# A change to a kernel

A Trainium2 kernel in Tile for eight cores. Each change is traced through the code before it is run; then its result is given, and at the end why.

## The inputs

From the reference program:

~~~python
kernel_name = 'mk_perceiver_d1_seqx_r2_0ef1a9'
~~~

The reference program's inputs, by name, type and shape, before any split over the cores:

~~~text
x: bfloat16 [1, 512, 512]
ctx_1024: bfloat16 [1, 8192, 512]
L0_xattn_Wq: bfloat16 [512, 512]
L0_xattn_bq: bfloat16 [512]
L0_xattn_Wk: bfloat16 [512, 512]
L0_xattn_bk: bfloat16 [512]
L0_xattn_Wv: bfloat16 [512, 512]
L0_xattn_bv: bfloat16 [512]
L0_xattn_We: bfloat16 [512, 512]
L0_xattn_be: bfloat16 [512]
L0_attn_W_qkva: bfloat16 [1536, 512]
L0_attn_gamma: bfloat16 [512]
L0_ffn_gate_w: bfloat16 [16, 512]
L0_ffn_w1: bfloat16 [16, 512, 512]
L0_ffn_w2: bfloat16 [16, 512, 512]
L0_ffn_shared_gu: bfloat16 [1024, 512]
L0_ffn_shared_down: bfloat16 [512, 512]
~~~

## The kernel

This version passes the check below.

~~~python
import concourse.bass as bass
import concourse.tile as tile
from concourse import mybir
BF = mybir.dt.bfloat16
F32 = mybir.dt.float32
I32 = mybir.dt.int32
ACT = mybir.ActivationFunctionType
ALU = mybir.AluOpType
AX = mybir.AxisListType
GROUPS = [list(range(8))]
SCALE = 1.0 / (32.0 ** 0.5)
LN_EPS = 1e-5
BIG = 1e26
MAGIC = float(0x5F3759DF)
TINY = LN_EPS * 1e-24 / 512.0
def input_shard_spec():
    every = ("core_a", "core_b", "hbm")
    return {
        "ctx_1024": (None, every, None),
        "L0_ffn_w1": (every, None, None),
        "L0_ffn_w2": (every, None, None),
    }
def kernel(tc, ins, outs):
    nc = tc.nc
    out = outs[0]
    pid = nc.partition_id()
    with tc.sbuf_pool(name="sb", bufs=1) as sb, \
            tc.psum_pool(name="ps", bufs=1, reuse_waits="tile") as psp, \
            tc.sbuf_pool(name="pp", bufs=6) as pp, \
            tc.manual_schedule():
        kept = {}
        def T(shape, dt, name):
            key = (name, *shape)
            if key not in kept:
                kept[key] = sb.tile(shape, dt, name=name)
            return kept[key]
        names = [0]
        def bank(b, shape=(128, 512)):
            names[0] += 1
            return psp.tile(list(shape), F32, name=f"b{names[0]}", offset=b * 2048)
        ring = [7]
        turn = [0]
        def ps_tile():
            turn[0] += 1
            return bank(ring[turn[0] % len(ring)])
        x = ins["x"][0]
        ctx = ins["ctx_1024"][0]
        xt = [T([128, 2, 512], BF, f"xt{c}") for c in range(2)]
        ctxT = [T([128, 4, 512], BF, f"ctxT{h}") for h in range(2)]
        wq = T([128, 4, 512], BF, "wq")
        wk = T([128, 4, 512], BF, "wk")
        wv = T([128, 4, 512], BF, "wv")
        we = T([128, 4, 512], BF, "we")
        w1T = [T([128, 4, 512], BF, f"w1T{e}") for e in range(2)]
        w2T = [T([128, 4, 512], BF, f"w2T{e}") for e in range(2)]
        wqg = T([128, 4, 1536], BF, "wqkvaT")
        guT = T([128, 4, 1024], BF, "guT")
        dnT = T([128, 4, 512], BF, "dnT")
        gwT = T([128, 4, 16], BF, "gwT")
        def wslice(key, lo, hi):
            return ins[key][:, lo:hi].rearrange("(k p) e -> p k e", p=128)
        def xload(c):
            nc.sync.dma_start(out=xt[c][:], in_=x[c * 256:(c + 1) * 256, :].rearrange("(q p) d -> p q d", p=128))
        xload(0)
        xload(1)
        nc.scalar.dma_start(out=wk[:, :, 0:128], in_=wslice("L0_xattn_Wk", 0, 128))
        nc.sync.dma_start_transpose(out=ctxT[0][:], in_=ctx[0:512, :])
        nc.scalar.dma_start(out=wv[:, :, 0:128], in_=wslice("L0_xattn_Wv", 0, 128))
        nc.scalar.preload_act_table_set("natural_log_exp_and_others")
        nc.sync.dma_start(out=wq[:, :, 0:128], in_=wslice("L0_xattn_Wq", 0, 128))
        nc.sync.dma_start_transpose(out=ctxT[1][:], in_=ctx[512:1024, :])
        for w, key in ((wq, "L0_xattn_Wq"), (wk, "L0_xattn_Wk"), (wv, "L0_xattn_Wv")):
            nc.sync.dma_start(out=w[:, :, 128:512], in_=wslice(key, 128, 512))
        nc.sync.dma_start(out=we[:], in_=wslice("L0_xattn_We", 0, 512))
        nc.sync.dma_start_transpose(out=wqg[:], in_=ins["L0_attn_W_qkva"][:, :])
        nc.sync.dma_start_transpose(out=gwT[:], in_=ins["L0_ffn_gate_w"][:, :])
        nc.sync.dma_start_transpose(out=guT[:], in_=ins["L0_ffn_shared_gu"][:, :])
        for e in range(2):
            nc.sync.dma_start_transpose(out=w1T[e][:], in_=ins["L0_ffn_w1"][e])
        nc.sync.dma_start_transpose(out=dnT[:], in_=ins["L0_ffn_shared_down"][:, :])
        for e in range(2):
            nc.sync.dma_start_transpose(out=w2T[e][:], in_=ins["L0_ffn_w2"][e])
        identb = T([128, 128], BF, "identb")
        nc.gpsimd.memset(identb[:], 1.0)
        nc.gpsimd.affine_select(out=identb[:], in_=identb[:], pattern=[[-1, 128]], compare_op=ALU.is_equal,
                                fill=0.0, base=0, channel_multiplier=1)
        braw = T([20, 128], BF, "braw")
        for i, key in enumerate(("L0_xattn_bk", "L0_xattn_bq", "L0_xattn_be", "L0_attn_gamma", "L0_xattn_bv")):
            nc.gpsimd.dma_start(out=braw[4 * i:4 * i + 4, :], in_=ins[key][:].rearrange("(k p) -> k p", p=128))
        bcol = T([128, 20], F32, "bcol")
        bk, bq, be, gam = (bcol[:, 4 * i:4 * i + 4] for i in range(4))
        bvh = T([128, 4], BF, "bvh")
        be2 = T([128, 4], F32, "be2")
        ones = T([128, 128], BF, "ones")
        nc.vector.memset(ones[:], 1.0 / 512.0)
        kT = T([128, 4, 1024], BF, "kT")
        qT = [T([128, 4, 256], BF, f"qT{c}") for c in range(2)]
        vaug = T([128, 8, 16, 33], BF, "vaug")
        nc.vector.memset(vaug[:, :, :, 32:33], 1.0)
        carry = [T([128, 4, 17], F32, f"carry{c}") for c in range(2)]
        nc.vector.memset(carry[0][:], 0.0)
        sel2 = T([128, 2, 32], BF, "sel2")
        nc.gpsimd.memset(sel2[:], 0.0)
        sel = sel2[:, 0, 0:16]
        own = T([128, 16], BF, "own")
        nc.gpsimd.tensor_copy(own[:], identb[:, bass.ds(pid * 16, 16)])
        def make_sel():
            self32 = T([128, 16], F32, "self32")
            nc.vector.tensor_reduce(out=self32[:], in_=identb[:].rearrange("p (r a) -> p a r", a=16), axis=AX.X, op=ALU.add)
            nc.vector.tensor_copy(sel, self32[:])
            nc.vector.tensor_copy(sel2[:, 1, 16:32], self32[:])
        epsb = T([128, 1], F32, "epsb")
        nc.vector.memset(epsb[:], LN_EPS)
        def warm(n, t):
            for i in range(n):
                nc.tensor.matmul(t[:, 0:128], lhsT=ones[:], rhs=ones[:], start=True, stop=True)
        def bc(ap, n=4):
            return ap.unsqueeze(1).to_broadcast([128, n, ap.shape[-1]])
        def rsqrt(out_, v, n, tag, eng=nc.vector):
            t = T([128, n], F32, "nr" + tag)
            eng.tensor_scalar(out=out_.bitcast(I32), in0=v.bitcast(I32), scalar1=-0.5, scalar2=MAGIC,
                              op0=ALU.mult, op1=ALU.add)
            for _ in range(2):
                eng.tensor_tensor(out=t[:], in0=out_, in1=out_, op=ALU.mult)
                if eng is nc.vector:
                    eng.scalar_tensor_tensor(out=t[:], in0=t[:], scalar=-0.5, in1=v, op0=ALU.mult, op1=ALU.mult)
                    eng.scalar_tensor_tensor(out=out_, in0=t[:], scalar=1.5, in1=out_, op0=ALU.add, op1=ALU.mult)
                else:
                    eng.tensor_tensor(out=t[:], in0=t[:], in1=v, op=ALU.mult)
                    eng.tensor_scalar(out=t[:], in0=t[:], scalar1=-0.5, scalar2=1.5, op0=ALU.mult, op1=ALU.add)
                    eng.tensor_tensor(out=out_, in0=out_, in1=t[:], op=ALU.mult)
        def biases(t):
            nc.tensor.matmul(t[:, 0:20], lhsT=braw[:], rhs=identb[0:20, 0:20], start=True, stop=True)
            nc.vector.tensor_copy(bcol[:], t[:, 0:20])
            nc.vector.tensor_copy(bvh[:], bcol[:, 16:20])
        xn0 = [T([128, 2, 512], BF, f"xn0_{c}") for c in range(2)]
        xc = [T([128, 4, 256], BF, f"xc{c}") for c in range(2)]
        mv = [T([128, 2, 2], F32, f"mv{c}") for c in range(2)]
        rstd = [T([128, 2], F32, f"rstd{c}") for c in range(2)]
        def x_stats(c, q):
            st = T([128, 2, 6], F32, f"bn{c}")
            nc.vector.bn_stats(out=st[:, q, :], in_=xt[c][:, q, :])
            nc.vector.bn_aggr(out=mv[c][:, q, :], in_=st[:, q, :])
        def x_rstd(c):
            nc.scalar.activation(rstd[c][:], mv[c][:, :, 1], ACT.Ln, bias=epsb[:])
            nc.scalar.activation(rstd[c][:], rstd[c][:], ACT.Exp, scale=-0.5)
        def x_norm(c):
            for q in range(2):
                nc.vector.tensor_scalar(out=xn0[c][:, q, :], in0=xt[c][:, q, :], scalar1=mv[c][:, q, 0:1],
                                        scalar2=rstd[c][:, q:q + 1], op0=ALU.subtract, op1=ALU.mult)
        def x_turn(c, half, t, eng="dve"):
            for i in range(2):
                m = 2 * half + i
                for q in range(2):
                    nc.tensor.matmul(t[:, i * 256 + q * 128:i * 256 + (q + 1) * 128], lhsT=xn0[c][:, q, m * 128:(m + 1) * 128],
                                     rhs=identb[:], start=(i == 0 and q == 0), stop=(i == 1 and q == 1))
            dst = xc[c][:, 2 * half:2 * half + 2, :].rearrange("p m t -> p (m t)")
            if eng == "act":
                nc.scalar.activation(dst, t, ACT.Identity)
            else:
                nc.vector.tensor_copy(dst, t)
        def q_proj(pairs, t):
            for i, (c, g) in enumerate(pairs):
                for k in range(4):
                    nc.tensor.matmul(t[:, i * 256:(i + 1) * 256], lhsT=wq[:, k, g * 128:(g + 1) * 128], rhs=xc[c][:, k, :],
                                     start=(i == 0 and k == 0), stop=(i == len(pairs) - 1 and k == 3))
            for i, (c, g) in enumerate(pairs):
                nc.vector.tensor_scalar(out=qT[c][:, g, :], in0=t[:, i * 256:(i + 1) * 256], scalar1=bq[:, g:g + 1], scalar2=None,
                                        op0=ALU.add)
        def k_proj(g, h, t, eng="dve"):
            for k in range(4):
                nc.tensor.matmul(t, lhsT=wk[:, k, g * 128:(g + 1) * 128], rhs=ctxT[h][:, k, :], start=(k == 0), stop=(k == 3))
            dst = kT[:, g, h * 512:(h + 1) * 512]
            if eng == "act":
                nc.scalar.activation(dst, t, ACT.Identity, bias=bk[:, g:g + 1])
            else:
                nc.vector.tensor_scalar(out=dst, in0=t, scalar1=bk[:, g:g + 1], scalar2=None, op0=ALU.add)
        def v_proj(g, h, t):
            for i in range(4):
                for k in range(4):
                    nc.tensor.matmul(t[:, i * 128:(i + 1) * 128], lhsT=ctxT[h][:, k, i * 128:(i + 1) * 128],
                                     rhs=wv[:, k, g * 128:(g + 1) * 128], start=(i == 0 and k == 0), stop=(i == 3 and k == 3))
            nc.vector.tensor_copy(vaug[:, 4 * h:4 * h + 4, 4 * g:4 * g + 4, 0:32],
                                  t.rearrange("p (i h e) -> p i h e", i=4, h=4))
        r1 = [[T([128, 2, 2, 128], BF, f"r1_{c}_{g}") for g in range(4)] for c in range(2)]
        r2 = [T([128, 8, 16], F32, f"r2_{c}") for c in range(2)]
        r3 = [T([128, 8, 4, 32], BF, f"r3_{c}") for c in range(2)]
        rw = [T([128, 2, 16], F32, f"rw_{c}") for c in range(2)]
        r4 = [[T([128, 512], BF, f"r4_{c}_{q}") for q in range(2)] for c in range(2)]
        r5 = [[T([128, 512], BF, f"r5_{c}_{q}") for q in range(2)] for c in range(2)]
        every = [t for c in range(2) for t in (*r1[c], r2[c], r3[c], rw[c], *r4[c], *r5[c])]
        def scores(i, c, g, ktp, safe=False):
            ts = [bank(2 * ((2 * i + pr) % 3), (128, 2, 2, 256)) for pr in range(2)]
            for kt in range(2):
                for pr in range(2):
                    for hh in range(2):
                        j = 2 * pr + hh
                        ko = (2 * ktp + kt) * 128
                        nc.tensor.matmul(ts[pr][:, hh, kt, :], lhsT=kT[32 * j:32 * j + 32, g, ko:ko + 128],
                                         rhs=qT[c][32 * j:32 * j + 32, g, :], start=not safe or kt == 0, stop=not safe)
            if safe:
                for j in range(4):
                    for kt in range(2):
                        nc.tensor.matmul(ts[j // 2][:, j % 2, kt, :], lhsT=pick[32 * j:32 * j + 32, 4 * g + j, :],
                                         rhs=mT[c][32 * j:32 * j + 32, :],
                                         start=False, stop=kt == 1)
            ps = []
            for pr in range(2):
                p = pp.tile([128, 2, 2, 256], BF, name="P")
                nc.scalar.activation(p[:], ts[pr][:], ACT.Exp, scale=SCALE)
                ps.append(p)
            return ps
        def av(g, ktp, pr, p, acc):
            for kt in range(2):
                for hh in range(2):
                    j = 2 * pr + hh
                    for qc in range(2):
                        first = ktp == 0 and pr == 0 and kt == 0 and hh == 0 and qc == 0
                        last = ktp == 3 and pr == 1 and kt == 1 and hh == 1 and qc == 1
                        nc.tensor.matmul(acc[:, qc, j, :], lhsT=p[:, hh, kt, qc * 128:(qc + 1) * 128],
                                         rhs=vaug[:, 2 * ktp + kt, 4 * g + j, :], start=first, stop=last)
        def finish_group(c, g, acc, cc, sems):
            ob = T([128, 2, 2, 128], BF, f"ob{c}_{g}")
            nc.vector.tensor_copy(ob[:, :, 0, :].rearrange("p q (h e) -> p q h e", e=32), acc[:, :, :, 0:32])
            dst = ob[:, :, 1, :].rearrange("p q (h e) -> p q h e", e=32)
            if (c, g) == (1, 3):
                nc.scalar.activation(dst, acc[:, :, :, 32:33].to_broadcast([128, 2, 4, 32]), ACT.Identity)
            else:
                sb4 = T([128, 2, 4, 1], BF, f"sb4_{c}_{g}")
                nc.vector.tensor_copy(sb4[:], acc[:, :, :, 32:33])
                nc.gpsimd.tensor_copy(dst, sb4[:].to_broadcast([128, 2, 4, 32]))
            inc = cc.remote_dma_broadcast_einops(
                r1[c][g][:].rearrange("p q v e -> p (q v e)"), ob[:].rearrange("p q v e -> p (q v e)"),
                remote_sem=sems[g], rearrange="R (S a) f -> S (R a) f")
            cc.wait_inc(sems[g], inc, acquire=[r1[c][g][:]])
        an = [T([128, 4, 32], BF, f"an{c}") for c in range(2)]
        u = [T([128, 4, 32], F32, f"u{c}") for c in range(2)]
        def merge(c, gs):
            n = len(gs)
            po = ps_tile()
            for i, g in enumerate(gs):
                r = r1[c][g]
                for v in range(2):
                    for q in range(2):
                        o = (v * n + i) * 32 + 16 * q
                        nc.tensor.matmul(po[:, o:o + 16], lhsT=r[:, q, v, :], rhs=sel,
                                         start=(i == 0 and q == 0 and v == 0), stop=(i == n - 1 and q == 1 and v == 1))
            w = n * 32
            rs = T([128, w], F32, f"rS{c}_{gs[0]}")
            sl = slice(gs[0], gs[-1] + 1)
            nc.vector.reciprocal(rs[:], po[:, w:2 * w])
            nc.vector.tensor_tensor(out=an[c][:, sl, :].rearrange("p g t -> p (g t)"), in0=po[:, 0:w], in1=rs[:], op=ALU.mult)
            nc.vector.tensor_tensor(out=u[c][:, sl, :].rearrange("p g t -> p (g t)"), in0=po[:, w:2 * w], in1=rs[:], op=ALU.max)
        xb = [T([128, 4, 2, 16], F32, f"xb{c}") for c in range(2)]
        xbc = [T([128, 4, 32], F32, f"xbc{c}") for c in range(2)]
        xbh = T([128, 4, 2, 32], BF, "xbh")
        wem = T([128, 4, 128], BF, "wem")
        def own_x(t):
            for m in range(4):
                for k in range(4):
                    nc.tensor.matmul(t[:, 256 + m:257 + m], lhsT=we[:, k, m * 128:(m + 1) * 128], rhs=bvh[:, k:k + 1],
                                     start=(m == 0 and k == 0), stop=False)
            for c in range(2):
                for m in range(4):
                    for q in range(2):
                        o = ((c * 4 + m) * 2 + q) * 16
                        nc.tensor.matmul(t[:, o:o + 16], lhsT=xt[c][:, q, m * 128:(m + 1) * 128], rhs=own[:],
                                         start=False, stop=(o == 240))
            nc.vector.tensor_tensor(out=be2[:], in0=t[:, 256:260], in1=be, op=ALU.add)
            for c in range(2):
                nc.vector.tensor_tensor(out=xb[c][:].rearrange("p m q a -> p m (q a)"),
                                        in0=t[:, c * 128:(c + 1) * 128].rearrange("p (m s) -> p m s", m=4),
                                        in1=be2[:].unsqueeze(2).to_broadcast([128, 4, 32]), op=ALU.add)
                nc.vector.tensor_copy(xbh[:, :, c, :], xb[c][:].rearrange("p m q a -> p m (q a)"))
        def centre_x(t):
            for m in range(4):
                nc.tensor.matmul(t[:, 0:64], lhsT=ones[:], rhs=xbh[:, m].rearrange("p c t -> p (c t)"), start=(m == 0), stop=(m == 3))
            for c in range(2):
                nc.vector.tensor_tensor(out=xbc[c][:], in0=xb[c][:].rearrange("p m q a -> p m (q a)"),
                                        in1=bc(t[:, c * 32:(c + 1) * 32]), op=ALU.subtract)
        def we_mean(g):
            s = T([128, 1], F32, f"wes{g}")
            nc.vector.tensor_reduce(out=s[:], in_=we[:, g, :], axis=AX.X, op=ALU.add)
            nc.vector.tensor_scalar(out=wem[:, g, :], in0=s[:].to_broadcast([128, 128]), scalar1=-1.0 / 512.0, scalar2=None,
                                    op0=ALU.mult)
        eps2 = {}
        for tag, val in (("a", TINY * 2.0 ** 42), ("f", LN_EPS)):
            eps2[tag] = T([128, 1], F32, "eps2" + tag)
            nc.vector.memset(eps2[tag][:], val)
        ln21 = T([128, 1], F32, "ln21")
        nc.vector.memset(ln21[:], 21.0 * 0.6931471805599453)
        def silu2(h, hid, n):
            t = pp.tile([128, 512], F32, name="s")
            nc.scalar.activation(t[:, 0:n], h, ACT.Tanh, scale=0.5)
            nc.vector.scalar_tensor_tensor(out=hid, in0=t[:, 0:n], scalar=1.0, in1=h, op0=ALU.add, op1=ALU.mult)
        def out_proj(c, gs, xp, first, last):
            for g in gs:
                for m in range(4):
                    wm = we[:, g, m * 128:(m + 1) * 128]
                    a = an[c][:, g, :]
                    nc.tensor.matmul(xp[:, m * 32:(m + 1) * 32], lhsT=wm, rhs=a, start=(first and g == gs[0] and m == 0), stop=False)
                    nc.tensor.matmul(xp[:, m * 32:(m + 1) * 32], lhsT=wem[:, g, :], rhs=a, start=False, stop=(last and m == 3 and g == gs[-1]))
        def out_plain(c, xq):
            for g in range(4):
                for m in range(4):
                    nc.tensor.matmul(xq[:, m * 32:(m + 1) * 32], lhsT=we[:, g, m * 128:(m + 1) * 128], rhs=an[c][:, g, :],
                                     start=(g == 0 and m == 0), stop=(g == 3 and m == 3))
        X = [{}, {}]
        def v3(ap):
            return ap.rearrange("p (m t) -> p m t", m=4)
        def inv_std(c, tag, st):
            rs = T([128, 32], F32, f"rs{tag}{c}")
            if c == 0:
                v = T([128, 32], F32, f"v{tag}{c}")
                nc.vector.tensor_scalar(out=v[:], in0=st[:, 0:32], scalar1=0.0 if tag == "a" else LN_EPS, scalar2=TINY,
                                        op0=ALU.add, op1=ALU.max)
                rsqrt(rs[:], v[:], 32, f"{tag}{c}")
            else:
                up = 2.0 ** 42 if tag == "a" else 1.0
                nc.scalar.activation(rs[:], st[:, 0:32], ACT.Ln, scale=up, bias=eps2[tag][:])
                nc.scalar.activation(rs[:], rs[:], ACT.Exp, scale=-0.5, bias=ln21[:] if tag == "a" else 0.0)
                nc.scalar.preload_act_table_set("exp_and_others")
            return rs
        def square_mean(c, tag, d):
            sq = T([128, 4, 32], BF, f"sq{tag}{c}")
            nc.vector.tensor_tensor(out=sq[:], in0=d[:], in1=d[:], op=ALU.mult)
            X[c]["sq" + tag] = sq
        def mean_mm(src):
            st = ps_tile()
            for m in range(4):
                nc.tensor.matmul(st[:, 0:32], lhsT=ones[:], rhs=src[:, m], start=(m == 0), stop=(m == 3))
            return st
        def s1_first(c, gs):
            X[c]["xp"] = ps_tile()
            out_proj(c, gs, X[c]["xp"], True, gs[-1] == 3)
        def s1_last(c):
            d = X[c]["d"] = T([128, 4, 32], F32, f"d{c}")
            nc.vector.tensor_tensor(out=d[:], in0=v3(X[c]["xp"][:, 0:128]), in1=xbc[c][:], op=ALU.add)
            square_mean(c, "a", d)
        def s2(c):
            d = X[c]["d"]
            st = mean_mm(X[c]["sqa"])
            rs = inv_std(c, "a", st)
            xn = X[c]["xn"] = T([128, 4, 32], BF, f"xn{c}")
            nc.vector.scalar_tensor_tensor(out=xn[:], in0=bc(rs[:]), scalar=TINY ** -0.5, in1=d[:], op0=ALU.min, op1=ALU.mult)
        def s2_x1(c):
            x1 = X[c]["x1"] = T([128, 4, 32], F32, f"x1_{c}")
            xq = ps_tile()
            out_plain(c, xq)
            nc.vector.tensor_tensor(out=x1[:], in0=v3(xq[:, 0:128]), in1=xb[c][:].rearrange("p m q a -> p m (q a)"), op=ALU.add)
        def s3(c, cc, sems):
            xn, x1 = X[c]["xn"], X[c]["x1"]
            if len(ring) > 2:
                ha, hv, hq = (ps_tile()[:, 0:128] for _ in range(3))
            else:
                hp = ps_tile()
                ha, hv, hq = (hp[:, i * 128:(i + 1) * 128] for i in range(3))
            for j, (h, e0) in enumerate(((ha, 8), (hv, 4), (hq, 0))):
                for i in range(4):
                    for k in range(4):
                        lone = len(ring) > 2
                        nc.tensor.matmul(h[:, i * 32:(i + 1) * 32], lhsT=wqg[:, k, (e0 + i) * 128:(e0 + i + 1) * 128], rhs=xn[:, k, :],
                                         start=(i == 0 and k == 0 and (lone or j == 0)),
                                         stop=(i == 3 and k == 3 and (lone or j == 2)))
            tz = T([128, 4, 2, 16], F32, f"tz{c}")
            a, a0 = az[c], a0z[c]
            ypl = T([128, 2, 128], F32, f"ypl{c}")
            pl, yl = ypl[:, 0, :], ypl[:, 1, :]
            nc.scalar.activation(tz[:].rearrange("p m q t -> p (m q t)"), ha, ACT.Tanh, scale=0.5)
            tv = tz[:].rearrange("p m q t -> p (m q) t")
            nc.vector.tensor_scalar(out=a[:, :, 1:16], in0=tv[:, :, 1:16], scalar1=0.5, scalar2=0.5, op0=ALU.mult, op1=ALU.add)
            nc.vector.tensor_scalar(out=a0[:, :, 0:1], in0=tv[:, :, 0:1], scalar1=0.5, scalar2=0.5, op0=ALU.mult, op1=ALU.add)
            a2 = a[:].rearrange("p s t -> p (s t)")
            nc.vector.tensor_tensor_scan(out=yl, data0=a2, data1=hv,
                                         initial=0.0, op0=ALU.mult, op1=ALU.add)
            nc.vector.tensor_tensor_scan(out=pl, data0=a2, data1=a0[:].rearrange("p s t -> p (s t)"),
                                         initial=0.0, op0=ALU.mult, op1=ALU.add)
            cy = T([128, 16], F32, f"cy{c}")
            nc.vector.tensor_copy(cy[:], ypl[:].rearrange("p v (s t) -> p (v s) t", t=16)[:, :, 15])
            inc = cc.remote_dma_broadcast_einops(r2[c][:], cy[:], remote_sem=sems[4], repeat="R p f -> S p R f")
            cc.wait_inc(sems[4], inc, acquire=[r2[c][:]])
            nc.vector.tensor_tensor(out=yl, in0=yl, in1=hq, op=ALU.mult)
            nc.vector.tensor_tensor(out=pl, in0=pl, in1=hq, op=ALU.mult)
            nc.vector.tensor_tensor(out=yl, in0=yl, in1=x1[:].rearrange("p m t -> p (m t)"), op=ALU.add)
            X[c]["pl"], X[c]["yl"] = pl, yl
            if c == 1:
                nc.vector.tensor_copy(yaz[1][:, :, 0], carry[0][:, :, 16])
        def s4(c):
            pa, ya = paz[c], yaz[c]
            rr = r2[c][:].rearrange("p r (v m q) -> p v m q r", v=2, m=4, q=2)
            nc.vector.tensor_copy(pa[:, :, 1:17].rearrange("p m (q r) -> p m q r", q=2), rr[:, 0])
            nc.vector.tensor_copy(ya[:, :, 1:17].rearrange("p m (q r) -> p m q r", q=2), rr[:, 1])
            nc.vector.tensor_tensor_scan(out=carry[c][:].rearrange("p m s -> p (m s)"),
                                         data0=pa[:].rearrange("p m s -> p (m s)"),
                                         data1=ya[:].rearrange("p m s -> p (m s)"),
                                         initial=0.0, op0=ALU.mult, op1=ALU.add)
            x2 = X[c]["x2"] = T([128, 4, 32], F32, f"x2_{c}")
            mine = carry[c][:, :, 0:16].rearrange("p m (q r) -> p m q r", q=2)[:, :, :, bass.ds(pid, 1)]
            nc.vector.tensor_tensor(out=x2[:].rearrange("p m (q t) -> p m q t", q=2),
                                    in0=X[c]["pl"].rearrange("p (m q t) -> p m q t", m=4, q=2),
                                    in1=mine.to_broadcast([128, 4, 2, 16]), op=ALU.mult)
            yl = v3(X[c]["yl"])
            x2h = X[c]["x2h"] = T([128, 4, 32], BF, f"x2h{c}")
            nc.vector.tensor_tensor(out=x2h[:], in0=x2[:], in1=yl, op=ALU.add)
            nc.vector.tensor_tensor(out=x2[:], in0=x2[:], in1=yl, op=ALU.add)
        def s5(c):
            x2 = X[c]["x2"]
            mt = mean_mm(X[c]["x2h"])
            d3 = X[c]["d3"] = T([128, 4, 32], F32, f"d{c}")
            nc.vector.tensor_tensor(out=d3[:], in0=x2[:], in1=bc(mt[:, 0:32]), op=ALU.subtract)
            square_mean(c, "f", d3)
            x2l = X[c]["x2l"] = T([128, 4, 32], BF, f"x2l{c}")
            nc.gpsimd.tensor_tensor(out=x2l[:], in0=x2[:], in1=X[c]["x2h"][:], op=ALU.subtract)
        def s6(c, cc, sems, between=lambda: None):
            d3 = X[c]["d3"]
            st = mean_mm(X[c]["sqf"])
            between()
            rs = inv_std(c, "f", st)
            xf = X[c]["xf"] = T([128, 4, 32], F32, f"xf{c}")
            xh = X[c]["xh"] = T([128, 4, 32], BF, f"xh{c}")
            nc.vector.tensor_tensor(out=xh[:], in0=d3[:], in1=bc(rs[:]), op=ALU.mult)
            inc = cc.remote_dma_broadcast_einops(r3[c][:].rearrange("p r m t -> p r (m t)"), xh[:].rearrange("p m t -> p (m t)"),
                                                 remote_sem=sems[5], repeat="R p f -> S p R f")
            cc.wait_inc(sems[5], inc, acquire=[r3[c][:]])
            nc.vector.tensor_tensor(out=xf[:], in0=d3[:], in1=bc(rs[:]), op=ALU.mult)
        def s7_router(c):
            xf = X[c]["xf"]
            lg = ps_tile()
            for k in range(4):
                nc.tensor.matmul(lg[0:32, 0:16], lhsT=xf[:, k, :], rhs=gwf[:, k, :], start=(k == 0), stop=(k == 3))
            t8 = T([32, 8], F32, f"t8{c}")
            lgs = T([32, 16], F32, f"lgs{c}")
            nc.vector.tensor_copy(lgs[:], lg[0:32, 0:16])
            nc.vector.max(out=t8[:], in_=lgs[:])
            nm = T([32, 1], F32, f"nm{c}")
            nc.vector.tensor_scalar(out=nm[:], in0=t8[:, 0:1], scalar1=-1.0, scalar2=None, op0=ALU.mult)
            ex = T([32, 16], F32, f"ex{c}")
            nc.scalar.activation(ex[:], lgs[:], ACT.Exp, bias=nm[:])
            X[c]["router"] = lgs, t8, ex
        def s7_weights(c, cc, sems):
            lgs, t8, ex = X[c]["router"]
            wt = T([32, 16], F32, f"wt{c}")
            ws = T([32, 1], F32, f"ws{c}")
            nc.vector.scalar_tensor_tensor(out=wt[:], in0=lgs[:], scalar=t8[:, 3:4], in1=ex[:], op0=ALU.is_ge, op1=ALU.mult)
            nc.vector.tensor_reduce(out=ws[:], in_=wt[:], axis=AX.X, op=ALU.add)
            nc.vector.reciprocal(ws[:], ws[:])
            nc.vector.tensor_scalar(out=wt[:], in0=wt[:], scalar1=ws[:, 0:1], scalar2=0.5, op0=ALU.mult, op1=ALU.mult)
            inc = cc.remote_dma_broadcast_einops(rw[c][:], wt[:], remote_sem=sems[6], repeat="R (q a) f -> S (R a) q f",
                                                 sizes={"a": 16})
            cc.wait_inc(sems[6], inc, acquire=[rw[c][:]])
        def s7_shared(c):
            xh = X[c]["xh"]
            gp = ps_tile()
            for i in range(8):
                for k in range(4):
                    nc.tensor.matmul(gp[:, i * 32:(i + 1) * 32], lhsT=guT[:, k, i * 128:(i + 1) * 128], rhs=xh[:, k, :],
                                     start=(i == 0 and k == 0), stop=(i == 7 and k == 3))
            sg = T([128, 128], F32, f"sg{c}")
            sh = X[c]["sh"] = T([128, 4, 32], BF, f"sh{c}")
            silu2(gp[:, 0:128], sg[:], 128)
            nc.vector.scalar_tensor_tensor(out=sh[:].rearrange("p m t -> p (m t)"), in0=sg[:], scalar=0.5, in1=gp[:, 128:256],
                                           op0=ALU.mult, op1=ALU.mult)
        def s8(c, n):
            e, i2 = divmod(n, 2)
            if n == 0:
                X[c]["hid"] = T([128, 2, 4, 256], BF, f"hid{c}")
            h = ps_tile()
            for i in range(2):
                for k in range(4):
                    io = (2 * i2 + i) * 128
                    nc.tensor.matmul(h[:, i * 256:(i + 1) * 256], lhsT=w1T[e][:, k, io:io + 128],
                                     rhs=r3[c][:, :, k, :].rearrange("p r (q a) -> p q r a", a=16),
                                     start=(i == 0 and k == 0), stop=(i == 1 and k == 3))
            t = pp.tile([128, 512], F32, name="s")
            nc.scalar.activation(t[:], h[:], ACT.Tanh, scale=0.5)
            X[c]["h", n] = t, h
        def s8_hid(c, n):
            e, i2 = divmod(n, 2)
            t, h = X[c]["h", n]
            nc.vector.scalar_tensor_tensor(out=X[c]["hid"][:, e, 2 * i2:2 * i2 + 2].rearrange("p i t -> p (i t)"), in0=t[:],
                                           scalar=1.0, in1=h[:], op0=ALU.add, op1=ALU.mult)
        def s9(c, q, e):
            if "wmy" not in X[c]:
                wmy = X[c]["wmy"] = T([128, 2, 2], F32, f"wmy{c}")
                nc.vector.tensor_copy(wmy[:], rw[c][:, :, bass.ds(pid * 2, 2)])
            wmy, hid = X[c]["wmy"], X[c]["hid"]
            o = X[c]["o", q, e] = ps_tile()
            for i in range(4):
                nc.tensor.matmul(o[:], lhsT=hid[:, e, i, 128 * q:128 * q + 128], rhs=w2T[e][:, i, :],
                                 start=(i == 0), stop=(i == 3))
            if e == 0:
                o0 = X[c]["o0", q] = pp.tile([128, 512], F32, name="s")
                nc.scalar.activation(o0[:], o[:], ACT.Identity, scale=wmy[:, q, 0:1])
        def s9_send(c, q, cc, sems):
            pt = T([128, 512], BF, f"pt{c}_{q}")
            nc.vector.scalar_tensor_tensor(out=pt[:], in0=X[c]["o", q, 1][:], scalar=X[c]["wmy"][:, q, 1:2],
                                           in1=X[c]["o0", q][:], op0=ALU.mult, op1=ALU.add)
            inc = cc.remote_dma_broadcast_einops(r4[c][q][:], pt[:], remote_sem=sems[7 + q], rearrange="R (S a) f -> S (R a) f")
            cc.wait_inc(sems[7 + q], inc, acquire=[r4[c][q][:]])
        def s10(c):
            fp = ps_tile()
            for i in range(4):
                nc.tensor.matmul(fp[0:32, :], lhsT=X[c]["sh"][:, i, :], rhs=dnT[:, i, :], start=(i == 0), stop=False)
            for m in range(4):
                for part in ("x2h", "x2l"):
                    nc.tensor.matmul(fp[0:32, m * 128:(m + 1) * 128], lhsT=X[c][part][:, m, :], rhs=identb[:],
                                     start=False, stop=(m == 3 and part == "x2l"))
            res = X[c]["res"] = T([32, 512], F32, f"res{c}")
            nc.scalar.activation(res[:], fp[0:32, :], ACT.Identity)
        def s11(c, q, cc, sems):
            fp = ps_tile()
            fo = T([32, 512], BF, f"fo{c}_{q}")
            nc.tensor.matmul(fp[0:32, :], lhsT=sel2[:, q, :], rhs=r4[c][q][:], start=True, stop=True)
            nc.vector.tensor_tensor(out=fo[:], in0=fp[0:32, :], in1=X[c]["res"][:], op=ALU.add)
            inc = cc.remote_dma_broadcast_einops(r5[c][q][:], fo[16 * q:16 * q + 16, :], remote_sem=sems[9 + q], repeat="R a f -> S (R a) f")
            cc.wait_inc(sems[9 + q], inc, acquire=[r5[c][q][:]])
            nc.sync.dma_start(out=out[0, c * 256 + q * 128:c * 256 + (q + 1) * 128, :], in_=r5[c][q][:])
        okb = [T([128, 128], BF, f"ok{c}") for c in range(2)]
        cnt = T([128, 1], F32, "cnt")
        rc = T([128, 8], F32, "rc")
        flag = T([128, 1], I32, "flag")
        def guard(c):
            nc.gpsimd.tensor_scalar(out=okb[c][:], in0=u[c][:].rearrange("p g t -> p (g t)"), scalar1=BIG, scalar2=None,
                                    op0=ALU.is_le)
        def guard_send(cc, sem):
            t = ps_tile()
            for c in range(2):
                nc.tensor.matmul(t[:, 0:128], lhsT=ones[:], rhs=okb[c][:], start=c == 0, stop=c == 1)
            junk = T([128, 128], F32, "junk")
            nc.scalar.activation(junk[:], t[:, 0:128], ACT.Identity, accum_out=cnt[:])
            inc = cc.remote_dma_broadcast_einops(rc[:].unsqueeze(2), cnt[:], remote_sem=sem, repeat="R p f -> S p R f")
            cc.wait_inc(sem, inc, acquire=[rc[:]])
        def guard_read():
            n = 8
            while n > 1:
                n //= 2
                nc.gpsimd.tensor_tensor(out=rc[:, 0:n], in0=rc[:, 0:n], in1=rc[:, n:2 * n], op=ALU.add)
            nc.gpsimd.tensor_scalar(out=flag[:], in0=rc[:, 0:1], scalar1=511.9, scalar2=None, op0=ALU.is_lt)
        def row_max(cc, sem):
            mx = T([128, 4, 16], F32, "mx")
            gm = T([128, 64], F32, "gm")
            m2 = T([128, 2], F32, "m2")
            hl = T([128, 4, 4, 2, 16], BF, "hl")
            for cq in range(4):
                c, qc = divmod(cq, 2)
                for hd in range(16):
                    g, j = divmod(hd, 4)
                    for h in range(2):
                        t = ps_tile()
                        nc.tensor.matmul(t[:], lhsT=qT[c][32 * j:32 * j + 32, g, qc * 128:(qc + 1) * 128],
                                         rhs=kT[32 * j:32 * j + 32, g, h * 512:(h + 1) * 512], start=True, stop=True)
                        nc.vector.tensor_reduce(out=m2[:, h:h + 1], in_=t[:], axis=AX.X, op=ALU.max)
                    nc.vector.tensor_tensor(out=mx[:, cq, hd:hd + 1], in0=m2[:, 0:1], in1=m2[:, 1:2], op=ALU.max)
            inc = cc.remote_dma_broadcast_einops(rm[:], mx[:].rearrange("p c h -> p (c h)"), remote_sem=sem,
                                                 repeat="R p f -> S p R f")
            cc.wait_inc(sem, inc, acquire=[rm[:]])
            nc.vector.tensor_reduce(out=gm[:], in_=rm[:].rearrange("p r f -> p f r"), axis=AX.X, op=ALU.max)
            g3 = gm[:].rearrange("p (c h) -> p c h", c=4)
            for j in range(4):
                nc.vector.tensor_copy(hl[:, :, j, 0, :], g3)
                nc.vector.tensor_tensor(out=hl[:, :, j, 1, :], in0=g3, in1=hl[:, :, j, 0, :], op=ALU.subtract)
            for cq in range(4):
                c, qc = divmod(cq, 2)
                t = ps_tile()
                nc.tensor.matmul(t[:, 0:128], lhsT=hl[:, cq].rearrange("p j v h -> p (j v h)"), rhs=identb[:], start=True, stop=True)
                nc.vector.tensor_copy(mT[c][:, qc * 128:(qc + 1) * 128], t[:, 0:128])
            nc.vector.tensor_scalar(out=pick, in0=sel.unsqueeze(2).to_broadcast([128, 16, 128]), scalar1=-1.0, scalar2=None,
                                    op0=ALU.mult)
        rm = T([128, 8, 64], F32, "rm")
        mT = [T([128, 256], BF, f"mT{c}") for c in range(2)]
        pick = wq[:].rearrange("p k (h e) -> p (k h) e", e=128)
        gwf = T([128, 4, 16], F32, "gwf")
        az, a0z, paz, yaz = ([T(sh, F32, f"{n}{c}") for c in range(2)] for n, sh in
                             (("az", [128, 8, 16]), ("a0z", [128, 8, 16]), ("paz", [128, 4, 17]), ("yaz", [128, 4, 17])))
        for t in (*az, *a0z, *paz, *yaz):
            nc.gpsimd.memset(t[:], 0.0)
        extras = []
        done = set()
        extras = []
        done = {("q", 0, 0), ("k", 0, 0), *(("q", 1, g) for g in range(1, 4))}
        def ex(key, fn, *args):
            extras.append((key, lambda: fn(*args, ps_tile()[:])))
        def pop():
            key, fn = extras.pop(0)
            fn()
            done.add(key)
        def need(*key):
            while key not in done:
                pop()
        ex(("v", 0, 0), v_proj, 0, 0)
        ex(("k", 0, 1), k_proj, 0, 1)
        ex(("v", 0, 1), v_proj, 0, 1)
        ex(("q", 1, 0), q_proj, [(1, 0)])
        for g in range(1, 4):
            ex(("q", 0, g), q_proj, [(0, g), (1, g)])
            for h in range(2):
                ex(("k", g, h), k_proj, g, h)
                ex(("v", g, h), v_proj, g, h)
        ex(("own",), own_x)
        ex(("centre",), centre_x)
        order = [(0, 0), (1, 0), (0, 1), (1, 1), (0, 2), (0, 3), (1, 2), (1, 3)]
        steps = [(c, g, ktp) for c, g in order for ktp in range(4)]
        wt_ = bank(6)
        x_stats(0, 0)
        x_stats(0, 1)
        x_rstd(0)
        x_stats(1, 0)
        x_norm(0)
        x_stats(1, 1)
        warm(55, wt_)
        x_turn(0, 0, bank(0)[:])
        x_turn(0, 1, bank(1)[:], eng="act")
        x_rstd(1)
        biases(bank(2))
        k_proj(0, 0, bank(4)[:], eng="act")
        x_norm(1)
        q_proj([(0, 0)], bank(3))
        x_turn(1, 0, bank(5)[:])
        x_turn(1, 1, bank(4)[:])
        for k in range(4):
            nc.gpsimd.tensor_scalar(out=wqg[:, k, :], in0=wqg[:, k, :], scalar1=gam[:, k:k + 1], scalar2=None, op0=ALU.mult)
        nc.gpsimd.tensor_copy(gwf[:], gwT[:])
        with tc.collective(replica_groups=GROUPS, shared_outs=[t[:] for t in (rc, *every)], sems=23) as cc:
            sems = [cc.sems[0:11], cc.sems[11:22]]
            P = {}
            acc = {}
            def do_av(i, pr):
                c, g, ktp = steps[i]
                need("v", g, ktp // 2)
                if (c, g) not in acc:
                    acc[c, g] = bank(6, (128, 2, 4, 33))
                av(g, ktp, pr, P[i][pr], acc[c, g])
                if ktp == 3 and pr == 1:
                    finish_group(c, g, acc[c, g], cc, sems[c])
            s0, s1 = sems
            plan = [
                (53, lambda: merge(0, [0, 1, 2, 3])),
                (54, lambda: (s1_first(0, [0, 1, 2, 3]), s1_last(0))),
                (55, lambda: s2(0)),
                (56, lambda: s2_x1(0)),
                (57, lambda: s3(0, cc, s0)),
                (60, lambda: merge(1, [0, 1])),
                (61, lambda: s4(0)),
                (62, lambda: s5(0)),
                (63, lambda: s6(0, cc, s0)),
            ]
            dve = {8: make_sel, 10: lambda: we_mean(0), 12: lambda: we_mean(1), 14: lambda: we_mean(2), 15: lambda: we_mean(3),
                   }
            n = len(steps)
            before, after = (1, 1, 1), (0, 0, 0)
            ring[:] = [6]
            for i in range(n + 1):
                if i < n:
                    c, g, ktp = steps[i]
                    need("q", c, g)
                    need("k", g, ktp // 2)
                    P[i] = scores(i, c, g, ktp)
                if i >= 2:
                    do_av(i - 2, 1)
                def slot(s):
                    if extras:
                        if s:
                            pop()
                    else:
                        while plan and plan[0][0] <= 2 * i + s and i < n:
                            plan.pop(0)[1]()
                early = i >= 1 and steps[i - 1][2] == 0
                if i < 3:
                    for _ in range(before[i]):
                        pop()
                else:
                    slot(early)
                if i == 0:
                    ring[:] = [7]
                if i == 3:
                    nc.scalar.preload_act_table_set("exp_and_others")
                if i >= 1:
                    do_av(i - 1, 0)
                if i < 3:
                    for _ in range(after[i]):
                        pop()
                else:
                    slot(not early)
                if i in dve:
                    dve[i]()
            do_av(n - 1, 1)
            assert not plan and not extras
            ring[:] = [0, 1, 2, 3, 4, 5]
            turn[0] = -1
            s7_shared(0)
            merge(1, [2])
            s1_first(1, [0, 1, 2])
            s7_router(0)
            guard(0)
            s8(0, 0)
            nc.scalar.preload_act_table_set("natural_log_exp_and_others")
            s7_weights(0, cc, s0)
            s8_hid(0, 0)
            merge(1, [3])
            out_proj(1, [3], X[1]["xp"], False, True)
            s1_last(1)
            s2(1)
            s2_x1(1)
            s3(1, cc, s1)
            s8(0, 1)
            s8(0, 2)
            s8_hid(0, 1)
            s8_hid(0, 2)
            s8(0, 3)
            nc.scalar.preload_act_table_set("natural_log_exp_and_others")
            guard(1)
            s10(0)
            guard_send(cc, cc.sems[22])
            s4(1)
            s8_hid(0, 3)
            s9(0, 0, 0)
            s5(1)
            s9(0, 0, 1)
            s9_send(0, 0, cc, s0)
            s6(1, cc, s1, lambda: s9(0, 1, 0))
            s7_shared(1)
            s7_router(1)
            s9(0, 1, 1)
            s9_send(0, 1, cc, s0)
            guard_read()
            s8(1, 0)
            s8_hid(1, 0)
            s7_weights(1, cc, s1)
            s8(1, 1)
            s8_hid(1, 1)
            s11(0, 0, cc, s0)
            s8(1, 2)
            s8_hid(1, 2)
            s8(1, 3)
            s11(0, 1, cc, s0)
            s8_hid(1, 3)
            s9(1, 0, 0)
            s9(1, 1, 0)
            s9(1, 0, 1)
            s9_send(1, 0, cc, s1)
            s9(1, 1, 1)
            s9_send(1, 1, cc, s1)
            s10(1)
            s11(1, 0, cc, s1)
            s11(1, 1, cc, s1)
        redo = nc.values_load(flag[0:1, 0:1], min_val=0, max_val=1, skip_runtime_bounds_check_because="a comparison's result")
        with tc.If(redo > 0):
            with tc.collective(replica_groups=GROUPS, shared_outs=[t[:] for t in (rm, *every)], sems=23) as cc:
                sems = [cc.sems[0:11], cc.sems[11:22]]
                ring[:] = [7]
                row_max(cc, cc.sems[22])
                for c in range(2):
                    sm = sems[c]
                    X[c] = {}
                    for g in range(4):
                        ac = bank(6, (128, 2, 4, 33))
                        for ktp in range(4):
                            ps = scores(ktp, c, g, ktp, safe=True)
                            for pr in range(2):
                                av(g, ktp, pr, ps[pr], ac)
                        finish_group(c, g, ac, cc, sm)
                    ring[:] = [0, 1, 2, 3, 4, 5]
                    merge(c, [0, 1, 2, 3])
                    s1_first(c, [0, 1, 2, 3])
                    s1_last(c)
                    s2(c)
                    s2_x1(c)
                    s3(c, cc, sm)
                    s4(c)
                    s5(c)
                    s6(c, cc, sm)
                    s7_shared(c)
                    s7_router(c)
                    s7_weights(c, cc, sm)
                    for n in range(4):
                        s8(c, n)
                        s8_hid(c, n)
                    for q in range(2):
                        for e in range(2):
                            s9(c, q, e)
                        s9_send(c, q, cc, sm)
                    s10(c)
                    for q in range(2):
                        s11(c, q, cc, sm)
                    ring[:] = [7]
~~~

## The check

Each version is built for the chip and then run in the instruction-level simulator with its race detector on. The run must end, and the outputs must be finite and agree with the reference within bounds. A version can fail by a data race, a semaphore race, a deadlock, NaN or inf, wrong values, a read of memory that it has not written, or a refusal by the build. The simulator fills memory that was never written with NaN and refuses most reads of bytes that still belong to an earlier tile. Tile gives a tile its slot at its first write; tiles of one tag take their slots in the order in which the code first writes them, while other ready work may be reordered; a deadlock over slots is found when the kernel is built.

## Change 1, to the kernel above

~~~diff
--- before.py
+++ after.py
@@ -403,9 +403,10 @@
             x2h = X[c]["x2h"] = T([128, 4, 32], BF, f"x2h{c}")
             nc.vector.tensor_tensor(out=x2h[:], in0=x2[:], in1=yl, op=ALU.add)
             nc.vector.tensor_tensor(out=x2[:], in0=x2[:], in1=yl, op=ALU.add)
-        def s5(c):
+        def s5(c, between=lambda: None):
             x2 = X[c]["x2"]
             mt = mean_mm(X[c]["x2h"])
+            between()
             d3 = X[c]["d3"] = T([128, 4, 32], F32, f"d{c}")
             nc.vector.tensor_tensor(out=d3[:], in0=x2[:], in1=bc(mt[:, 0:32]), op=ALU.subtract)
             square_mean(c, "f", d3)
@@ -455,6 +456,9 @@
                 for k in range(4):
                     nc.tensor.matmul(gp[:, i * 32:(i + 1) * 32], lhsT=guT[:, k, i * 128:(i + 1) * 128], rhs=xh[:, k, :],
                                      start=(i == 0 and k == 0), stop=(i == 7 and k == 3))
+            X[c]["gp"] = gp
+        def s7_sh(c):
+            gp = X[c]["gp"]
             sg = T([128, 128], F32, f"sg{c}")
             sh = X[c]["sh"] = T([128, 4, 32], BF, f"sh{c}")
             silu2(gp[:, 0:128], sg[:], 128)
@@ -497,16 +501,19 @@
                                            in1=X[c]["o0", q][:], op0=ALU.mult, op1=ALU.add)
             inc = cc.remote_dma_broadcast_einops(r4[c][q][:], pt[:], remote_sem=sems[7 + q], rearrange="R (S a) f -> S (R a) f")
             cc.wait_inc(sems[7 + q], inc, acquire=[r4[c][q][:]])
-        def s10(c):
-            fp = ps_tile()
-            for i in range(4):
-                nc.tensor.matmul(fp[0:32, :], lhsT=X[c]["sh"][:, i, :], rhs=dnT[:, i, :], start=(i == 0), stop=False)
+        def s10x(c):
+            fp = X[c]["fp"] = bank(6 + c)
             for m in range(4):
                 for part in ("x2h", "x2l"):
                     nc.tensor.matmul(fp[0:32, m * 128:(m + 1) * 128], lhsT=X[c][part][:, m, :], rhs=identb[:],
-                                     start=False, stop=(m == 3 and part == "x2l"))
-            res = X[c]["res"] = T([32, 512], F32, f"res{c}")
-            nc.scalar.activation(res[:], fp[0:32, :], ACT.Identity)
+                                     start=(m == 0 and part == "x2h"), stop=False)
+        def s10d(c, ks=range(4)):
+            fp = X[c]["fp"]
+            for i in ks:
+                nc.tensor.matmul(fp[0:32, :], lhsT=X[c]["sh"][:, i, :], rhs=dnT[:, i, :], start=False, stop=(i == 3))
+            if 3 in ks:
+                res = X[c]["res"] = T([32, 512], F32, f"res{c}")
+                nc.scalar.activation(res[:], fp[0:32, :], ACT.Identity)
         def s11(c, q, cc, sems):
             fp = ps_tile()
             fo = T([32, 512], BF, f"fo{c}_{q}")
@@ -634,113 +641,102 @@
                     finish_group(c, g, acc[c, g], cc, sems[c])
             s0, s1 = sems
             plan = [
-                (53, lambda: merge(0, [0, 1, 2, 3])),
-                (54, lambda: (s1_first(0, [0, 1, 2, 3]), s1_last(0))),
-                (55, lambda: s2(0)),
-                (56, lambda: s2_x1(0)),
-                (57, lambda: s3(0, cc, s0)),
-                (60, lambda: merge(1, [0, 1])),
-                (61, lambda: s4(0)),
-                (62, lambda: s5(0)),
-                (63, lambda: s6(0, cc, s0)),
+                (51, lambda: merge(0, [0, 1, 2, 3])),
+                (52, lambda: (s1_first(0, [0, 1, 2, 3]), s1_last(0))),
+                (53, lambda: s2(0)),
+                (54, lambda: s2_x1(0)),
+                (56, lambda: s3(0, cc, s0)),
+                (60, lambda: s4(0)),
+                (61, lambda: s5(0)),
+                (62, lambda: s6(0, cc, s0)),
             ]
             dve = {8: make_sel, 10: lambda: we_mean(0), 12: lambda: we_mean(1), 14: lambda: we_mean(2), 15: lambda: we_mean(3),
                    }
             n = len(steps)
-            before, after = (1, 1, 1), (0, 0, 0)
             ring[:] = [6]
+            def place(h):
+                while not extras and plan and plan[0][0] <= h:
+                    plan.pop(0)[1]()
             for i in range(n + 1):
                 if i < n:
                     c, g, ktp = steps[i]
                     need("q", c, g)
                     need("k", g, ktp // 2)
                     P[i] = scores(i, c, g, ktp)
-                if i >= 2:
-                    do_av(i - 2, 1)
-                def slot(s):
-                    if extras:
-                        if s:
-                            pop()
-                    else:
-                        while plan and plan[0][0] <= 2 * i + s and i < n:
-                            plan.pop(0)[1]()
-                early = i >= 1 and steps[i - 1][2] == 0
-                if i < 3:
-                    for _ in range(before[i]):
-                        pop()
+                if i >= 1:
+                    do_av(i - 1, 0)
+                if i == 3:
+                    nc.scalar.preload_act_table_set("exp_and_others")
+                if extras:
+                    pop()
                 else:
-                    slot(early)
+                    place(2 * i)
                 if i == 0:
                     ring[:] = [7]
-                if i == 3:
-                    nc.scalar.preload_act_table_set("exp_and_others")
                 if i >= 1:
-                    do_av(i - 1, 0)
-                if i < 3:
-                    for _ in range(after[i]):
-                        pop()
-                else:
-                    slot(not early)
+                    do_av(i - 1, 1)
+                place(2 * i + 1)
                 if i in dve:
                     dve[i]()
-            do_av(n - 1, 1)
             assert not plan and not extras
             ring[:] = [0, 1, 2, 3, 4, 5]
             turn[0] = -1
             s7_shared(0)
-            merge(1, [2])
+            merge(1, [0, 1, 2])
+            s7_sh(0)
+            nc.scalar.preload_act_table_set("natural_log_exp_and_others")
+            s7_router(0)
             s1_first(1, [0, 1, 2])
-            s7_router(0)
             guard(0)
-            s8(0, 0)
-            nc.scalar.preload_act_table_set("natural_log_exp_and_others")
-            s7_weights(0, cc, s0)
-            s8_hid(0, 0)
             merge(1, [3])
+            s10x(0)
             out_proj(1, [3], X[1]["xp"], False, True)
             s1_last(1)
+            s7_weights(0, cc, s0)
+            s10d(0, range(2))
             s2(1)
             s2_x1(1)
+            s10d(0, range(2, 4))
             s3(1, cc, s1)
-            s8(0, 1)
-            s8(0, 2)
-            s8_hid(0, 1)
-            s8_hid(0, 2)
-            s8(0, 3)
+            for n in range(3):
+                s8(0, n)
+            for n in range(3):
+                s8_hid(0, n)
             nc.scalar.preload_act_table_set("natural_log_exp_and_others")
             guard(1)
-            s10(0)
             guard_send(cc, cc.sems[22])
             s4(1)
+            s5(1, lambda: s9(0, 0, 0))
+            s6(1, cc, s1, lambda: s9(0, 1, 0))
+            s7_shared(1)
+            s7_sh(1)
+            s7_router(1)
+            s8(0, 3)
             s8_hid(0, 3)
-            s9(0, 0, 0)
-            s5(1)
+            guard_read()
+            s10x(1)
+            s8(1, 0)
+            s8_hid(1, 0)
             s9(0, 0, 1)
             s9_send(0, 0, cc, s0)
-            s6(1, cc, s1, lambda: s9(0, 1, 0))
-            s7_shared(1)
-            s7_router(1)
-            s9(0, 1, 1)
-            s9_send(0, 1, cc, s0)
-            guard_read()
-            s8(1, 0)
-            s8_hid(1, 0)
             s7_weights(1, cc, s1)
             s8(1, 1)
             s8_hid(1, 1)
-            s11(0, 0, cc, s0)
+            s9(0, 1, 1)
+            s9_send(0, 1, cc, s0)
             s8(1, 2)
             s8_hid(1, 2)
             s8(1, 3)
+            s8_hid(1, 3)
+            s11(0, 0, cc, s0)
+            s9(1, 0, 0)
             s11(0, 1, cc, s0)
-            s8_hid(1, 3)
-            s9(1, 0, 0)
             s9(1, 1, 0)
             s9(1, 0, 1)
             s9_send(1, 0, cc, s1)
             s9(1, 1, 1)
             s9_send(1, 1, cc, s1)
-            s10(1)
+            s10d(1)
             s11(1, 0, cc, s1)
             s11(1, 1, cc, s1)
         redo = nc.values_load(flag[0:1, 0:1], min_val=0, max_val=1, skip_runtime_bounds_check_because="a comparison's result")
@@ -770,6 +766,7 @@
                     s5(c)
                     s6(c, cc, sm)
                     s7_shared(c)
+                    s7_sh(c)
                     s7_router(c)
                     s7_weights(c, cc, sm)
                     for n in range(4):
@@ -779,7 +776,8 @@
                         for e in range(2):
                             s9(c, q, e)
                         s9_send(c, q, cc, sm)
-                    s10(c)
+                    s10x(c)
+                    s10d(c)
                     for q in range(2):
                         s11(c, q, cc, sm)
                     ring[:] = [7]
~~~

### Trace

1. Diff in order.
   - `s5` gains a `between` call after its mean matmul.
   - `s7_shared` stops after its matmuls and stores `X[c]["gp"]`; the new `s7_sh` does the silu and writes `sh`.
   - `s10` becomes `s10x` (residual matmuls into `bank(6 + c)`, now opening the group) and `s10d(c, ks)` (the `dnT` matmuls, then `res`).
   - The plan moves earlier and loses `merge(1, [0, 1])`.
   - The step loop runs both halves of `av` for step i-1 inside trip i; `slot`, `before` and `after` go, `place` arrives.
   - The tail is reordered, with `merge(1, [0, 1, 2])` replacing two merges.
   - The redo branch calls `s7_sh`, `s10x`, `s10d`.

2. Does `between` in `s5` lose `mt`? In the tail the call is `s5(1, lambda: s9(0, 0, 0))`. The mean goes to one ring bank and `s9` takes the next, while `d3` reads `mt` afterwards. With ring length 6 these are different banks. In the plan `s5(0)` has the empty default, so bank 7 is not taken twice.

3. Extras, by hand. Trip 0 pops ("v",0,0) while `ring` is [6], then the ring becomes [7]. Trip 1: scores, then `do_av(0, 0)` opens `acc` in bank 6. Its predecessor there is the v_proj tile, whose copy was issued in trip 0, so the tile wait is on earlier work. Trip 1 pops ("k",0,1), and trip 2 needs exactly that. Trip 2 pops ("v",0,1), and trip 3's `do_av(2, 0)` needs it. Trip 3 pops ("q",1,0), and trip 4 needs it.

4. Middle and end of the extras. Trip 4 pops q(0,1), 5 k(1,0), 6 v(1,0), 7 k(1,1), 8 v(1,1); step 8 is (0,1,0) and has its q and k. Trips 9 to 13 give group 2, 14 to 18 group 3, 19 `own_x`, 20 `centre_x`: 21 extras over trips 0 to 20. Group 2 starts at step 16, group 3 at 20. The first plan entry is 51, in trip 25, so `xb` and `xbc` exist by then.

5. Is `merge(0, ...)` at 51 too early? (0,3) is steps 20 to 23; `do_av(23, 1)` in trip 24 calls `finish_group(0, 3)`, with its send and `cc.wait_inc(..., acquire=[r1[c][g][:]])`. `place(51)` is in trip 25. All four r1 buffers are acquired. `make_sel` ran in trip 8 and the last `we_mean` in trip 15.

6. Does the plan drain? Keys 51, 52, 53, 54, 56, 60, 61, 62 are met at `place(2 * i)` or `place(2 * i + 1)`; 62 is met at trip 31. The assertion holds. Bank 7 serves merge, xp, st, xq, hp, mt, st in turn, each read by its own function before the next tile. `s3(0)` sees ring length 1 and packs three results in one bank with one start.

7. P slots and score banks: P[i] is made in trip i and both halves are consumed in trip i+1, so at most four are live out of 6. Score pair 2i+1 reuses pair 2i-2, whose exp was issued in trip i-1. `bank(6)` for the next group waits on the copies in `finish_group`, issued earlier. No wait points forward in the program.

8. Tail banks, counting from turn -1. gp0 0, po 1, lg0 2, xp1 3, po 4, st 5, xq 0, s3 1/2/3, s8(0,0..2) 4/5/0, guard 1, mt 2, o(0,0,0) 3, st 4, o(0,1,0) 5, gp1 0, lg1 1, h(0,3) 2, h(1,0) 3, o(0,0,1) 4, h(1,1) 5, o(0,1,1) 0, h(1,2) 1, h(1,3) 2, s11 3, o(1,0,0) 4, s11 5, o(1,1,0) 0, o(1,0,1) 1, o(1,1,1) 2, s11 3, 4.

9. Is any of these taken while still to be read? xq on 0 follows `s7_sh(0)`. s3's third tile on 3 follows `s1_last(1)`. `s8(0, 2)` on 0 follows x1. gp1 on 0 follows `for n in range(3): s8_hid(0, n)`. h(1,0) on 3 follows the activation of o(0,0,0). o(1,0,0) on 4 follows `s9_send(0, 0)`, and o(1,1,0) on 0 follows `s9_send(0, 1)`. All close in program order.

10. `s10x` accumulation. The Trainium skill's PSUM page says the first-matmul flag clears bits over the whole 2 KiB bank for the written quadrants, and a later matmul overwrites where the bit is clear. `start=(m == 0 and part == "x2h")` clears bank 6 for partitions 0-31; m=1..3 x2h overwrite their columns, x2l adds, and the four `dnT` products add over all 512 columns. Both orders of the sum agree apart from rounding. No other group uses banks 6 or 7 meanwhile: the ring is [0..5].

11. Who used those banks last? Bank 6 held acc (1,3), read by vector and scalar in `finish_group(1, 3)`; bank 7 held st of `s6(0)`, read by `inv_std`. Tile orders the first write after them, since they are earlier tiles on the same bytes. `x2h` and `x2l` come from `s5`, before each `s10x`; `sh` comes from `s7_sh`, before `s10d`. `res` is written only when 3 is in `ks`: true for range(2, 4) and range(4).

12. The "s" tag, 6 slots: silu0, h00, h01, h02, o0(0,0), o0(0,1), silu1, h03, h10, h11, h12, h13, o0(1,0), o0(1,1). Before the eleventh, h12, `s9_send(0, 0)` has read o0(0,0). o0(0,1) is read before it too: `s9_send(0, 1)` precedes `s8(1, 2)`. silu1 and h03 are read before it by `s7_sh(1)` and `s8_hid(0, 3)`. No slot deadlock.

13. Hidden data: `s9(0, q, 0)` reads `hid[:, 0]`, filled by n=0 and 1; `s9(0, q, 1)` needs n=2 and 3, and `s8_hid(0, 3)` comes before it. Rebinding `n` in the tail loops comes after its last use as `len(steps)`.

14. Merge of three: w=96, 192 columns of one bank, a single start. `rS1_0` gets width 96 in place of 64 while `rS1_2` goes: no net growth. `an[1]` for group 3 is written before `out_proj(1, [3], ...)`.

15. Tables: the natural-log set is preloaded before the router's Exp and before `s2(1)`; `inv_std` returns to the exp set before `s3`'s Tanh. The next switch comes after `s8(0, 2)`, and `s6(1)` returns again before `s7_sh(1)`.

16. Exchanges: each send still sits immediately before its wait, on its own semaphore, in the same order on every core; `guard_read` follows `guard_send`. In the redo branch, bank 6 or 7 is taken after acc or ring tiles were read, and the ring returns to [7] only after `s10d`.

17. Weighing: no step leaves a fault. The riskiest new access is the long-open group in bank 6 or 7. It closes by `ring[:] = [0, 1, 2, 3, 4, 5]` together with the single start in `s10x`. The forecast is a pass.

Verdict before the run: it passes the check (chance of passing: 88 in 100).

### Result

The version passed the check.

## Why change 1 passed

A near version deadlocked:

~~~text
concourse.bass_interp.DeadlockException: Deadlock detected!
Tile b139_2368 (needed by I-2369, InstMatmult from kernel.py::493) is waiting for a slot of tag 'offset=14336 bytes=2048 bufs=1 align_bytes=32' of pool 'ps' (bufs=1); all of that tag's slots are held by b131_2275.
If the tiles on a line above must be live at the same time, raise bufs= for their tag or give some of them another tag.
If tiles on the same bytes must be live at the same time, give one of them other bytes, for example with offset= or a larger ring window.
Core 0, ins I-2370, InstMatmult from kernel.py::493 deadlocked waiting for instruction I-2369, InstMatmult from kernel.py::493 to start in instruction I-2370
[cut]
~~~

From that version to this one:

~~~diff
--- before.py
+++ after.py
@@ -503,5 +503,5 @@
             cc.wait_inc(sems[7 + q], inc, acquire=[r4[c][q][:]])
         def s10x(c):
-            fp = X[c]["fp"] = ps_tile()
+            fp = X[c]["fp"] = bank(6 + c)
             for m in range(4):
                 for part in ("x2h", "x2l"):
@@ -680,5 +680,5 @@
                     dve[i]()
             assert not plan and not extras
-            ring[:] = [0, 1, 2, 3, 4, 5, 7, 6]
+            ring[:] = [0, 1, 2, 3, 4, 5]
             turn[0] = -1
             s7_shared(0)
~~~

The open residual group is the riskiest point. `s10x(1)` writes its tile well before `s10d(1)` finishes it, and `h10`, `s9(0, 0, 1)`, `h11`, `s9(0, 1, 1)`, `h12`, `h13`, `s11(0, 0)` and `s9(1, 0, 0)` take the first eight of the twelve ring tiles drawn in between. `fp = X[c]["fp"] = bank(6 + c)` with `ring[:] = [0, 1, 2, 3, 4, 5]` keeps that tile off the ring, so no `ps_tile()` before `s10d(1)` asks for its bank.

The near version took it with `ps_tile()` from `[0, 1, 2, 3, 4, 5, 7, 6]`. Counting the tail's draws from 0, the tile of `s10x(1)` is draw 22, index 6, bank 7. Draw 30, the `s9(1, 0, 0)` output, wraps to bank 7 as well. The message's offset 14336 is 7 x 2048, and b139 is eight names after b131. The code names 108 banks before the tail, so draw 22 is b131, the open `fp`, and draw 30 is b139, the `s9(1, 0, 0)` output; line 493 in the message, counted back from the hunk at 503, is the matmul of `s9`. That matmul waits for a slot whose last use, `s10d(1)`, stands later in the code, behind that matmul on the tensor queue.

The deciding rule comes from the message and code: a ring bank is free again only after its tile's last use. The old `s10` also used `ps_tile()`, but opened and closed its group within one call and copied the result at once.

On a chip. No chip run of this version is shown, and a pass in the simulator leaves that open.

The trace in hindsight. The forecast was right. Step 10 decided it, with step 17 naming the same line: the open group sits in bank 6 or 7 and the ring is [0..5]. The near run shows what happens when it is on the ring. A false statement: step 11, "`x2h` and `x2l` come from `s5`"; `x2h` is written in `s4` and only `x2l` in `s5`. The conclusion survives, because `s4` also precedes each `s10x`. The bank sequence of step 8 and the 21 extras of steps 3 and 4 recount correctly. The pass settles the doubt over slots of banks and of the "s" tag. No step rested on a left-out line.

To carry over. When a change lets a PSUM group stay open across other code, count the ring draws between its first write and its last use. If they reach the ring's length, the ring comes back to the tile's bank before its last use; a bank that the ring does not hand out in between is one cure.
